# A change to a kernel

A Trainium2 kernel in raw Bass. Each change is traced through the code before it is run; then its result is given, and at the end why.

## The inputs

From the reference program:

~~~python
kernel_name = 'mk_seq_preln_d1_jaxref_r4_292138'
_drawn_inputs = setup_inputs
def setup_inputs(seed: int=0):
    np.random.seed(seed)
    _w = jnp.asarray
    def _L0_attn_setup():
        import jax, jax.numpy as jnp
        import numpy as np
        DIM = 256
        N_HEADS = 16
        HEAD_DIM = DIM // N_HEADS
        D_LATENT = 64
        B, T = (1, 1024)
        key = jax.random.key(seed)
        ks = jax.random.split(key, 6)
        s = 0.02
        return {'x': jax.random.normal(ks[0], (B, T, DIM), dtype=jnp.float32), 'W_DKV': jax.random.normal(ks[1], (DIM, D_LATENT), dtype=jnp.float32) * s, 'W_UK': jax.random.normal(ks[2], (D_LATENT, DIM), dtype=jnp.float32) * s, 'W_UV': jax.random.normal(ks[3], (D_LATENT, DIM), dtype=jnp.float32) * s, 'W_UQ': jax.random.normal(ks[4], (DIM, DIM), dtype=jnp.float32) * s, 'W_O': jax.random.normal(ks[5], (DIM, DIM), dtype=jnp.float32) * s}
    _L0_attn_in = _L0_attn_setup()
    def _L0_ffn_setup():
        import jax, jax.numpy as jnp
        import numpy as np
        D_MODEL = 256
        D_FF = 512
        NUM_EXPERTS = 8
        TOP_K = 2
        BATCH, SEQ = (2, 512)
        key = jax.random.key(seed)
        ks = jax.random.split(key, 5)
        s = 0.02
        x = jax.random.normal(ks[0], (BATCH, SEQ, D_MODEL), jnp.float32)
        Wr = jax.random.normal(ks[1], (D_MODEL, NUM_EXPERTS), jnp.float32) * s
        temp = jnp.ones((1,), jnp.float32)
        W1 = jax.random.normal(ks[2], (NUM_EXPERTS, D_MODEL, 2 * D_FF), jnp.float32) * s
        b1 = jnp.zeros((NUM_EXPERTS, 2 * D_FF), jnp.float32)
        W2 = jax.random.normal(ks[3], (NUM_EXPERTS, D_FF, D_MODEL), jnp.float32) * s
        b2 = jnp.zeros((NUM_EXPERTS, D_MODEL), jnp.float32)
        return {'x': x, 'Wr': Wr, 'temp': temp, 'W1': W1, 'b1': b1, 'W2': W2, 'b2': b2}
    _L0_ffn_in = _L0_ffn_setup()
    _d = {'L0_attn_x': _L0_attn_in['x'], 'L0_attn_W_DKV': _L0_attn_in['W_DKV'], 'L0_attn_W_UK': _L0_attn_in['W_UK'], 'L0_attn_W_UV': _L0_attn_in['W_UV'], 'L0_attn_W_UQ': _L0_attn_in['W_UQ'], 'L0_attn_W_O': _L0_attn_in['W_O'], 'L0_ffn_Wr': _L0_ffn_in['Wr'], 'L0_ffn_temp': _L0_ffn_in['temp'], 'L0_ffn_W1': _L0_ffn_in['W1'], 'L0_ffn_b1': _L0_ffn_in['b1'], 'L0_ffn_W2': _L0_ffn_in['W2'], 'L0_ffn_b2': _L0_ffn_in['b2']}
    _x0 = _d['L0_attn_x']
    _d['L0_attn_x'] = jax.random.normal(jax.random.fold_in(jax.random.key(seed), 1), (4, 1024, 256), dtype=_x0.dtype)
    del _x0
    return _d
def setup_inputs(seed=0):
    import zlib
    import numpy as np
    out = dict(_drawn_inputs(seed))
    spreads = {'L0_ffn_b1': (0.0, 0.8), 'L0_ffn_b2': (0.0, 0.8)}
    factors = {'L0_attn_W_DKV': 8.0,
     'L0_attn_W_UK': 8.0,
     'L0_attn_W_UV': 8.0,
     'L0_attn_W_UQ': 8.0,
     'L0_attn_W_O': 8.0,
     'L0_ffn_W1': 3.029,
     'L0_ffn_W2': 3.007}
    for name, (base, spread) in spreads.items():
        noise = np.random.default_rng([zlib.crc32(name.encode()), seed]).standard_normal(out[name].shape)
        drawn = base * np.exp(spread * noise) if base else spread * noise
        out[name] = jnp.asarray(drawn.astype(out[name].dtype))
    for name, factor in factors.items():
        out[name] = (out[name] * factor).astype(out[name].dtype)
    return out
~~~

## The kernel

This version passes the check below. Parts that the changes do not touch are left out, as marked.

~~~python
import math
from contextlib import ExitStack
import concourse.bass as bass
from concourse import mybir
F32 = mybir.dt.float32
F32R = mybir.dt.float32r
BF16 = mybir.dt.bfloat16
I32 = mybir.dt.int32
ALU = mybir.AluOpType
ACT = mybir.ActivationFunctionType
AX = mybir.AxisListType
P = 128
BATCH, SEQ, D = 4, 1024, 256
NTOK = BATCH * SEQ
DC = D // P
# ... lines 16 to 18 left out
NQUAD = BATCH * HEADS // QUAD
# ... lines 20 to 50 left out
def project_phase(nc, block, life, dram, stacks, room, x, w_dkv, w_uk, w_uv, w_uq):
    with ExitStack() as ctx:
# ... lines 53 to 56 left out
        def sem(name):
            return life.enter_context(nc.semaphore(name))
# ... lines 59 to 62 left out
        wuq = sb("a_wuq", [P, DC, D])
        wuk = sb("a_wuk", [LAT, D])
        wuq_rh = sb("a_wuq_rh", [P, DC, D])
        wuk_rh = sb("a_wuk_rh", [LAT, D])
        wuv = sb("a_wuv", [LAT, D])
        x_in = pair(sb, "a_x", [P, TPC, D])
# ... lines 69 to 75 left out
        xn = pair(sb, "a_xn", [P, TPC, D])
# ... lines 77 to 80 left out
        v_out = pair(sb, "a_v", [P, TPC, D])
# ... lines 82 to 117 left out
        def _(sp):
# ... lines 119 to 146 left out
            for n in range(NCHUNK):
                step(n)
                if n == STACKS_AT:
                    stored(NCHUNK // BATCH)
# ... lines 151 to 200 left out
        def _(act):
            def turned(n, c):
                act.wait_ge(xT_ps_ok, n + 1)
                nc.scalar.activation(xnT[c][:].rearrange("p c n -> p (c n)"), tv_ps[:], ACT.Copy).then_inc(xnT_ok, 1)
            def first(n, c, s):
                act.wait_ge(qk_ps_ok[s], n + 1)
                act.wait_ge(part_out[s][c], (rounds(n, c) + 1) * 16)
                nc.scalar.activation(part[s][c][:, :, (0, 2)[s], :], qk_ps[s][:], ACT.Copy).then_inc(part1_ok[s], 1)
            def second(n, c, s):
                act.wait_ge(rest_ok[s], n + 2)
                nc.scalar.activation(part[s][c][:, :, 1, :], rest[s][c][:], ACT.Copy).then_inc(part2_ok[s], 1)
            def leave_v(n, c):
                act.wait_ge(v_ps_ok, n + 1)
                act.wait_ge(v_st[c], (rounds(n, c) + 1) * 16)
                nc.scalar.activation(v_out[c][:].rearrange("p t d -> p (t d)"), tv_ps[:], ACT.Copy).then_inc(v_ok, 1)
# ... lines 216 to 272 left out
        def _(pe):
# ... lines 274 to 282 left out
            def step(n, c, left):
# ... lines 284 to 306 left out
                for t in range(TPC):
                    last = nc.tensor.matmul(tv_ps[:, t * D:(t + 1) * D], ckvT[:, t * P:(t + 1) * P], wuv[:],
# ... lines 309 to 330 left out
class Stacks:
# ... lines 332 to 347 left out
    def load(self, sp, g):
# ... lines 349 to 358 left out
        sp.dma_start(self.v[g % 2][:], self.dram["v"].rearrange("(b t p) d -> b p t d", b=BATCH, p=P)[
# ... lines 360 to 375 left out
W_COLS = W1_COLS + FC * D
# ... lines 377 to 439 left out
def attention_phase(nc, block, life, dram, stacks, projected, room, banks, route, weights):
# ... lines 441 to 460 left out
    def sem(name):
        return life.enter_context(nc.semaphore(name))
# ... lines 463 to 488 left out
    route.follow(place["turn", NQUAD - 1] % NM, prob_sc_ok, prob_ok, pv_ok, max_done, rows_ok, v_aug_ok, acc_out,
# ... lines 490 to 493 left out
    def _(sp):
# ... lines 495 to 505 left out
        for g in range(NQUAD + 2):
# ... lines 507 to 518 left out
            if g == NQUAD - 1:
                route.sync_first(sp)
            if g == NQUAD:
                route.sync_second(sp)
            if g >= 2:
                store(g - 2)
            if g in (8, 12, NQUAD - 1):
                route.denominators(sp, (8, 12, NQUAD - 1).index(g))
            if g in (11, 14):
                route.store_inverse(sp, (11, 14).index(g))
            if g == NQUAD:
                route.sync_third(sp)
# ... lines 531 to 533 left out
    def _(pool):
# ... lines 535 to 545 left out
        route.constants(pool)
        for unit in range(TOTAL):
# ... lines 548 to 551 left out
            if unit == ROOT_AT:
                route.inverse_root(pool)
            if unit in SCATTER_AT:
                n = SCATTER_AT.index(unit)
                route.first_scatter(pool, (2 * n, 2 * n + 1))
# ... lines 557 to 563 left out
    def _(dve):
# ... lines 565 to 586 left out
        for unit in range(TOTAL):
            g = unit // UNITS
            if unit in INVERT_AT:
                route.invert(dve, INVERT_AT.index(unit))
# ... lines 591 to 606 left out
    def _(act):
        def acc_copy(g, half):
# ... lines 609 to 611 left out
            nc.scalar.activation(ctx_out[g % 2][:, half * HALF:(half + 1) * HALF], acc_ps[:],
                                 ACT.Copy).then_inc(acc_out[half], 1)
        def rows_copy(g):
# ... lines 615 to 617 left out
            nc.scalar.activation(max_rows[g % 2][:], turned_ps(g), ACT.Copy).then_inc(rows_ok, 1)
        for unit in range(-LEAD, TOTAL):
# ... lines 620 to 628 left out
            if unit == POWER_AT:
                route.exponent(act, 0)
# ... lines 631 to 639 left out
    def _(pe):
# ... lines 641 to 703 left out
        for unit in range(TOTAL + LEAD + LAG):
            if turned_at(unit) is not None:
                max_rows_transposed(turned_at(unit))
            for n in range(unit * QUAD, (unit + 1) * QUAD):
# ... lines 708 to 711 left out
                if TOTAL <= unit < TOTAL + LEAD:
                    route.between(pe, n - TOTAL * QUAD)
# ... lines 714 to 716 left out
BT = SEQ // P
REGION = NTOK + P
ROW_W, ROW_ID, ROW = D, D + 1, D + 2
# ... lines 720 to 742 left out
class Route:
    def __init__(self, nc, life, early, freed, low, bias, banks, dram, x, w_o, w_r, temp, b_dram, weights, loaded,
                 second_row, out):
        def sem(name):
            return life.enter_context(nc.semaphore(name))
# ... lines 748 to 753 left out
        self.wo = freed("c_wo", [P, DC, D])
# ... lines 755 to 757 left out
        self.selectors = weights.raw[:, W_STAGES, 1, 0:BT * D].rearrange("p (t n) -> p t n", t=BT)
        self.x2 = [freed("c_x2_0", [P, BT, D])]
        self.scale = freed("c_scale", [P, DC, SEQ])
        self.x2.append(freed("c_x2_1", [P, BT, D]))
# ... lines 762 to 764 left out
        self.first_row = [early("c_first_row0", [P, BT, ROW]), low("c_first_row1", [P, BT, ROW])]
        self.second_row = [low("c_second_row0", [P, BT, ROW]), second_row]
# ... lines 767 to 805 left out
        self.second_weight = two(early, "r_second_weight", [P, BT])
        self.chosen = early("r_chosen", [P, EXPERTS, BT], BF16)
        self.before = early("r_before", [P, P], BF16)
# ... lines 809 to 841 left out
        self.step = sem("c_step")
# ... lines 843 to 849 left out
        self.copy_ok = sem("c_copy_ok")
# ... lines 851 to 858 left out
        self.first_in_slot = two(sem, "r_first_in_slot")
        self.second_in_slot = sem("r_second_in_slot")
        self.second_ok = sem("r_second_ok")
# ... lines 862 to 864 left out
        self.tables_ok = sem("r_tables_ok")
# ... lines 866 to 892 left out
    def heads_of(self, b):
        return self.heads[:] if b < BATCH - 1 else self.last_heads
    def load_heads(self, sp, b):
        if 0 < b < BATCH - 1:
            sp.wait_ge(self.proj_ok, b * PAIRS)
        context = self.dram["ctx"].rearrange("g (q s) n -> s (g q) n", s=2)[0]
        sp.dma_start(self.heads_of(b), context[b * D:(b + 1) * D, :].rearrange("(c p) n -> p c n", p=P)).then_inc(
# ... lines 900 to 938 left out
    def sync(self, sp):
# ... lines 940 to 947 left out
        sp.dma_start(self.out[NTOK:OUT_ROWS, :], pad_row[:, 0:D]).then_inc(self.spare_st, 16)
# ... lines 949 to 951 left out
        sp.wait_ge(self.second_in_slot, 16 * BT * 2)
# ... lines 953 to 959 left out
        for e in range(EXPERTS):
            first = sp.value_load(self.pad_slot[0:1, e:e + 1], min_val=0, max_val=EXPERTS * REGION - P)
            sp.dma_start(dram["rows"][bass.ds(first, P), :], pad_row[:]).then_inc(self.spare_st, 16)
    def rows_written(self, eng, batches):
        for p in range(2):
            eng.wait_ge(self.first_in_slot[p], 16 * BT * ((batches + 1 - p) // 2))
        eng.wait_ge(self.second_in_slot, 16 * BT * batches)
    def pads_written(self, eng):
        eng.wait_ge(self.spare_st, 16 * (2 + EXPERTS))
    def tokens_written(self, eng):
        for p in range(2):
            eng.wait_ge(self.x2_st[p], 16 * BATCH // 2)
    def constants(self, pool):
        nc = self.nc
        for tile, value in ((self.ident, 0.0), (self.before, 1.0), (self.ones, 1.0), (self.start, 0.0),
                            (self.ones_row, 1.0), (self.minus_half, -0.5)):
            nc.gpsimd.memset(tile[:], value).then_inc(self.zeroed, 1)
        pool.wait_ge(self.zeroed, 6)
        nc.gpsimd.affine_select(out=self.ident[:], in_=self.ident[:], compare_op=ALU.not_equal, fill=1.0, base=0,
                                pattern=[[-1, P]], channel_multiplier=1).then_inc(self.const_ok, 1)
        nc.gpsimd.affine_select(out=self.before[:], in_=self.before[:], compare_op=ALU.is_gt, fill=0.0, base=0,
                                pattern=[[1, P]], channel_multiplier=-1).then_inc(self.const_ok, 1)
        for tile, pattern, base0, by in ((self.order, [[0, BT], [-1, EXPERTS]], EXPERTS, 0),
                                         (self.token_f, [[P, BT]], 0, 1),
                                         (self.tile_index, [[1, TABLE]], 0, 0),
                                         (self.region, [[REGION, EXPERTS]], 0, 0),
                                         (self.apart[:, 0:1], [[0, 1]], -AHEAD_OF * REGION, 0),
                                         (self.apart[:, 1:SEGMENTS], [[0, EXPERTS]], REGION, 0)):
            nc.gpsimd.iota(tile[:], pattern, base=base0, channel_multiplier=by,
                           allow_small_or_imprecise_dtypes=True).then_inc(self.const_ok, 1)
    def inverse_root(self, pool):
        nc, var_eps, root, newton = self.nc, self.var_eps, self.root, self.newton
        pool.wait_ge(self.mean_var_ok, 1)
        nc.gpsimd.tensor_scalar(var_eps[:], self.mean_var[:, :, 1], EPS, None, ALU.add).then_inc(self.root_chain, 1)
        pool.wait_ge(self.root_chain, 1)
        nc.gpsimd.tensor_tensor(root[:], var_eps[:], self.minus_half[:], ALU.pow).then_inc(self.root_chain, 1)
        pool.wait_ge(self.root_chain, 2)
        nc.gpsimd.tensor_tensor(newton[:], root[:], root[:], ALU.mult).then_inc(self.root_chain, 1)
        pool.wait_ge(self.root_chain, 3)
        nc.gpsimd.tensor_tensor(newton[:], newton[:], var_eps[:], ALU.mult).then_inc(self.root_chain, 1)
        pool.wait_ge(self.root_chain, 4)
        nc.gpsimd.tensor_scalar(newton[:], newton[:], -0.5, 1.5, ALU.mult, ALU.add).then_inc(self.root_chain, 1)
        pool.wait_ge(self.root_chain, 5)
        nc.gpsimd.tensor_tensor(self.rstd[:], root[:], newton[:], ALU.mult).then_inc(self.rstd_ok, 1)
    def scatter(self, pool, b, k, row, done, these=range(BT)):
        pool.wait_ge(self.slot_ok, TOP * b + k + 1)
        for t in these:
            to = bass.IndirectOffsetOnAxis(ap=self.slot[b % 2][:, k, t:t + 1], axis=0)
            self.nc.gpsimd.indirect_dma_start(out=self.dram["rows"], out_offset=to, in_=row[:, t, :],
                                              in_offset=None).then_inc(done, 16)
    def first_scatter(self, pool, these):
        self.scatter(pool, 0, 0, self.first_row[0], self.first_in_slot[0], these)
    def gpsimd(self, pool):
        nc, pad_row = self.nc, self.pad_row
        pool.wait_ge(self.first_in_slot[0], 16 * BT)
        nc.gpsimd.tensor_copy(self.first_row[0][:, :, ROW_W], self.second_weight[0][:]).then_inc(self.second_ok, 1)
        pool.wait_ge(self.second_ok, 1)
        self.scatter(pool, 0, 1, self.first_row[0], self.second_in_slot)
        for p in range(2):
            pool.wait_ge(self.ctx_st[p], 32 * (NQUAD // 2))
        nc.gpsimd.memset(pad_row[:], 0.0).then_inc(self.zeroed, 1)
        pool.wait_ge(self.zeroed, 7)
        nc.gpsimd.iota(pad_row[:, ROW_ID:ROW].bitcast(I32), [[0, 1]], base=NTOK,
# ... lines 1023 to 1028 stand in the diff
            nc.gpsimd.tensor_copy(second_row[:, :, ROW_ID].bitcast(I32), self.token_id[b % 2][:]).then_inc(
                self.second_ok, 1)
            pool.wait_ge(self.second_ok, 2 * b + 1)
            pool.wait_ge(self.copy_ok, b)
            self.scatter(pool, b, 1, second_row, self.second_in_slot)
    def invert(self, dve, b):
        dve.wait_ge(self.den_in_ok[b % 2], 16 * (b // 2 + 1))
        if b:
            dve.wait_ge(self.inv_den_st, 16 * b)
        self.nc.vector.reciprocal(self.inv_den[:], self.den_in[b % 2][:]).then_inc(self.inv_den_ok, 1)
    def vector(self, dve):
        nc = self.nc
        done = [0]
        top, one_hot, rank, key = self.top, self.one_hot, self.rank, self.key
        start, base, place, running = self.start, self.base, self.place, self.running
        def then(ins):
            done[0] += 1
            ins.then_inc(self.step, 1)
            dve.wait_ge(self.step, done[0])
        def wide(ap, n=EXPERTS):
            return ap.unsqueeze(2).to_broadcast([P, ap.shape[1], n])
        def scale_heads(b):
            dve.wait_ge(self.heads_in_ok, 16 * (b + 1))
            dve.wait_ge(self.scale_in_ok, 16 * DC * (b + 1))
            for k in range(SCALES):
                half = slice(k // DC * CHUNK, (k // DC + 1) * CHUNK)
                nc.vector.tensor_tensor(self.heads[:, k % DC, half], self.heads[:, k % DC, half],
                                        self.scale[:, k % DC, half], ALU.mult).then_inc(self.heads_ok, 1)
        def scale_last_heads():
            heads = self.last_heads
            dve.wait_ge(self.heads_in_ok, 16 * BATCH)
            for k in range(SCALES):
                dve.wait_ge(self.spread_ok, k + 1)
                half = slice(k // DC * CHUNK, (k // DC + 1) * CHUNK)
                nc.vector.tensor_tensor(heads[:, k % DC, half], heads[:, k % DC, half], self.wide[k][:],
                                        ALU.mult).then_inc(self.heads_ok, 1)
        def residual(b):
            x2 = self.x2[b % 2]
            dve.wait_ge(self.x_in_ok[b % 2], 16 * (b // 2 + 1))
            for t in range(PAIRS):
                dve.wait_ge(self.proj_ok, b * PAIRS + t + 1)
                rows = x2[:, 2 * t:2 * t + 2, :]
                nc.vector.tensor_tensor(rows, rows, self.project_bank(b, t)[:].rearrange("p (i d) -> p i d", i=2),
                                        ALU.add).then_inc(self.x2_ok, 1)
                if t:
                    statistics(b, t - 1)
                if b == 2 and t == 1:
                    select_heads()
                    self.invert(dve, 3)
            last = statistics(b, PAIRS - 1)
            then(last)
        def select_heads():
            dve.wait_ge(self.pv_ok, TOTAL)
            columns = self.ident[:].rearrange("p (h t) -> p t h", t=BT).unsqueeze(3)
            nc.vector.tensor_copy(self.selectors.rearrange("p t (h d) -> p t h d", d=HD),
                                  columns.to_broadcast([P, BT, HEADS, HD])).then_inc(self.selectors_ok, 1)
        def statistics(b, t):
            dve.wait_ge(self.x2_ok, b * PAIRS + t + 1)
            for i in range(2):
                last = nc.vector.bn_stats(self.stats[:, 2 * t + i, :], self.x2[b % 2][:, 2 * t + i, :])
            return last
        def moments(b):
            for t in range(BT):
                last = nc.vector.bn_aggr(self.mean_var[:, t, :], self.stats[:, t, :])
# ... lines 1093 to 1098 left out
        def first_normalise():
            x2, row = self.x2[0], self.first_row[0]
            dve.wait_ge(self.rstd_ok, 1)
            for t in range(PAIRS + 1):
                if t < PAIRS:
                    for i in (2 * t, 2 * t + 1):
                        last = nc.vector.tensor_scalar(row[:, i, 0:D], x2[:, i, :], self.mean_var[:, i, 0:1],
# ... lines 1106 to 1144 left out
        def slots(b):
            first_row, power, total, token_f = self.first_row[b % 2], self.power, self.total, self.token_f
            if b == 3:
                dve.wait_ge(self.second_in_slot, 16 * BT * 2)
            then(nc.vector.tensor_tensor(base[:], self.region[:], start[:], ALU.add))
            nc.vector.tensor_copy(first_row[:, :, ROW_ID].bitcast(I32), token_f[:])
# ... lines 1151 to 1166 left out
            nc.vector.tensor_copy(first_row[:, :, ROW_W], total[:])
            nc.vector.tensor_tensor(self.second_weight[b % 2][:], power[:], total[:], ALU.mult)
# ... lines 1169 to 1197 left out
        def tables():
# ... lines 1199 to 1203 left out
            then(nc.vector.tensor_reduce(tiles[:, 1:SEGMENTS], experts_passed.rearrange("p n e -> p e n"), AX.X,
                                         ALU.add))
            then(nc.vector.tensor_tensor(tiles[:, 2:3], tiles[:, 2:3], tiles[:, 0:1], ALU.subtract))
            then(nc.vector.tensor_tensor_scan(self.tiles_end[:], self.ones_row[:, 0:SEGMENTS], tiles[:], 0.0, ALU.mult,
                                              ALU.add))
            then(nc.vector.scalar_tensor_tensor(out=self.jump[:], in0=tiles[:], scalar=-float(P), in1=self.apart[:],
                                                op0=ALU.mult, op1=ALU.add))
            then(nc.vector.tensor_tensor(passed[:], wide(tile_index[:], SEGMENTS),
                                         self.tiles_end[:].unsqueeze(1).to_broadcast([P, TABLE, SEGMENTS]),
                                         ALU.is_ge))
            then(nc.vector.tensor_reduce(tile_f[:], passed[:], AX.X, ALU.add))
            then(nc.vector.tensor_tensor(passed[:], passed[:],
                                         self.jump[:].unsqueeze(1).to_broadcast([P, TABLE, SEGMENTS]),
                                         ALU.mult))
            then(nc.vector.tensor_reduce(self.jumped, passed[0:1], AX.X, ALU.add))
            then(nc.vector.tensor_tensor(same[:], self.row_of_tile[:], self.jumped, ALU.add))
            then(nc.vector.tensor_scalar(self.tile_row[:], same[:], float(EXPERTS * REGION), None, ALU.min))
            dve.sem_inc(self.tile_row_ok, 1)
            then(nc.vector.tensor_scalar(same[:], tile_f[0:1, :], 0.0, 2.0, ALU.is_equal, ALU.mult))
            then(nc.vector.scalar_tensor_tensor(out=same[:], in0=tile_f[0:1, :], scalar=float(SEGMENTS - 1),
                                                in1=same[:], op0=ALU.min, op1=ALU.add))
            then(nc.vector.tensor_scalar(self.tile_expert[:], same[:], -1.0, None, ALU.add))
            nc.vector.tensor_copy(self.tiles_done[:], self.tiles_end[0:1, :])
            then(nc.vector.tensor_tensor(same[:, 1:TABLE], tile_f[0:1, 1:TABLE], tile_f[0:1, 0:TABLE - 1],
                                         ALU.is_equal))
            then(nc.vector.scalar_tensor_tensor(out=same[:, 1:TABLE], in0=tile_f[0:1, 1:TABLE],
                                                scalar=float(SEGMENTS - 1), in1=same[:, 1:TABLE], op0=ALU.is_le,
                                                op1=ALU.mult))
            nc.vector.tensor_scalar(same[:, 0:1], tile_f[0:1, 0:1], 0.0, None, ALU.mult)
            then(nc.vector.tensor_scalar(same[:, 1:TABLE], same[:, 1:TABLE], 1.0, None, ALU.mult))
            nc.vector.tensor_scalar(self.fresh[:], same[:], -16.0, 16.0, ALU.mult, ALU.add).then_inc(self.tables_ok, 1)
            dve.wait_ge(self.tables_ok, 1)
        dve.wait_ge(self.const_ok, 8)
        scale_heads(0)
        residual(0)
        moments(0)
        self.invert(dve, 2)
        dve.wait_ge(self.small_in, 48)
        then(nc.vector.reciprocal(self.inv_temp[:], self.temp_in[:]))
        first_normalise()
        scale_heads(1)
        choose(0)
        slots(0)
        residual(1)
        moments(1)
        scale_heads(2)
        shift(1)
        residual(2)
        moments(2)
        scale_last_heads()
        choose(1)
        slots(1)
        filled_by_two()
        shift(2)
        residual(3)
        moments(3)
        shift(3)
        choose(2)
        slots(2)
        full_tiles()
        choose(3)
        slots(3)
        pad_slots()
        tables()
# ... lines 1268 to 1277 stand in the diff
            nc.scalar.activation(self.second_row[b == 1][:, :, 0:D], self.first_row[b % 2][:, :, 0:D],
                                 ACT.Copy).then_inc(self.copy_ok, 1)
        def root(b):
            act.wait_ge(self.inv_var_ok, b)
            nc.scalar.activation(self.root[:], self.inv_var[:], ACT.Sqrt).then_inc(self.root_ok, 1)
        def normalise(b, evacuated):
            act.wait_ge(self.shift_ok, b)
            if b >= 2:
                act.wait_ge(self.first_in_slot[b % 2], 16 * BT * (b // 2))
                if b == 2:
                    act.wait_ge(self.second_in_slot, 16 * BT)
            for i in range(BT):
                last = nc.scalar.activation(self.first_row[b % 2][:, i, 0:D], self.x2[b % 2][:, i, :], ACT.Identity,
                                            bias=self.shift[:, i:i + 1], scale=self.rstd[:, i:i + 1])
                if i % 2:
                    last.then_inc(self.xn_ok, 1)
                    if i >= 3 and evacuated:
                        evacuate(b, i // 2 - 1)
            if evacuated:
                evacuate(b, PAIRS - 1)
        def evacuate(b, t):
            act.wait_ge(self.xnT_ps_ok, b * PAIRS + t + 1)
            nc.scalar.activation(self.xnT[t % 2][:].rearrange("p t c n -> p (t c n)"), self.turn_bank(b, t)[:],
                                 ACT.Copy).then_inc(self.xnT_ok, 1)
        act.wait_ge(self.pv_ok, TOTAL)
        root(1)
        normalise(1, True)
        self.exponent(act, 1)
        root(2)
        copy(1)
        normalise(2, True)
        root(3)
        normalise(3, False)
        self.exponent(act, 2)
        for t in range(PAIRS):
            evacuate(3, t)
        copy(2)
        self.exponent(act, 3)
    def narrow_bank(self, kind, b, t):
        return self.ring[NARROW.index((kind, b, t)) % len(self.ring)]
    def project_bank(self, b, t):
        return self.narrow_bank("project", b, t) if b < 2 else self.wide[t]
    def turn_bank(self, b, t):
        return self.turn_ps[t % 2] if b else self.narrow_bank("turn", 0, t)
    def narrow_free(self, pe, item):
        n = NARROW.index(item) - len(self.ring)
        if n >= 0:
            kind, b, t = NARROW[n]
            pe.wait_ge(self.x2_ok if kind == "project" else self.xnT_ok, b * PAIRS + t + 1)
    def project(self, pe, b, t):
        if b == 0 and t == 0:
            pe.wait_ge(self.small_in, 48)
        pe.wait_ge(self.heads_ok, b * SCALES + (2 * t * P // CHUNK + 1) * DC)
        if b < 2:
            self.narrow_free(pe, ("project", b, t))
        else:
            pe.wait_ge(self.x2_ok, (b - 1) * PAIRS + (t + 1 if b > 2 else PAIRS))
        for i in range(2):
            for c in range(DC):
                last = self.nc.tensor.matmul(self.project_bank(b, t)[:, i * D:(i + 1) * D],
                                             self.heads_of(b)[:, c, (2 * t + i) * P:(2 * t + i + 1) * P],
                                             self.wo[:, c, :], start=(c == 0), stop=(c == DC - 1))
        last.then_inc(self.proj_ok, 1)
    def turn(self, pe, b, t):
# ... lines 1342 to 1346 left out
        for i in range(2):
            for c in range(DC):
                last = self.nc.tensor.transpose(self.turn_bank(b, t)[:, (i * DC + c) * P:(i * DC + c + 1) * P],
                                                self.first_row[b % 2][:, 2 * t + i, c * P:(c + 1) * P],
# ... lines 1351 to 1382 left out
    def spread_inverse(self, pe, k):
        c = k % DC
        if k == 0:
            pe.wait_ge(self.selectors_ok, 1)
            pe.wait_ge(self.inv_den_ok, BATCH)
# ... lines 1388 to 1422 left out
def expert_phase(nc, block, life, route, weights, dram, room, banks, bias, loaded, out):
    def sb(name, shape, dt=F32):
        return room(name, shape, dt)
    def sem(name):
        return life.enter_context(nc.semaphore(name))
    ident, tile_expert, tile_row = route.ident, route.tile_expert, route.tile_row
    U, B = SLOT_UNROLL, ROW_BUFS
    LOOPS = (SLOT_TILES - SLOT_LEAD) // U
    rows = [sb(f"e_rows{n}", [P, ROW]) for n in range(B)]
    rowsT = [[sb(f"e_rowsT_{part}{n}", [P, D], F32R) for n in range(2)] for part in ("hi", "lo")]
    g_sum = [sb(f"e_g_sum{n}", [P, FF]) for n in range(2)]
    gate = [sb(f"e_gate{n}", [P, FF]) for n in range(2)]
    hidden = [sb(f"e_hidden{n}", [P, FF]) for n in range(2)]
    hiddenT = [[sb(f"e_hiddenT_{part}{n}", [P, FF], F32R) for n in range(2)] for part in ("hi", "lo")]
    token = [sb(f"e_token{n}", [P, 1], I32) for n in range(B)]
    y = [sb(f"e_y{n}", [P, D]) for n in range(B)]
    rowsT_ps = banks[0][:, 0:D]
    hiddenT_ps = banks[1]
    a_ps, g_ps = banks[2:4], banks[4:6]
    y_ps = [bank[:, 0:D] for bank in banks[6:8]]
    rows_ok = [sem(f"e_rows_ok{n}") for n in range(B)]
    rowsT_ps_ok = sem("e_rowsT_ps_ok")
    rowsT_hi_ok = sem("e_rowsT_hi_ok")
    rowsT_ok = sem("e_rowsT_ok")
    g_ok = sem("e_g_ok")
    a_ok = sem("e_a_ok")
    g_sum_ok = sem("e_g_sum_ok")
    a_sum_ok = sem("e_a_sum_ok")
    y_sum_ok = sem("e_y_sum_ok")
    gate_ok = sem("e_gate_ok")
    hidden_ok = sem("e_hidden_ok")
    hiddenT_ps_ok = sem("e_hiddenT_ps_ok")
    hiddenT_hi_ok = sem("e_hiddenT_hi_ok")
    hiddenT_ok = sem("e_hiddenT_ok")
    y_ps_ok = sem("e_y_ps_ok")
    y_ok = sem("e_y_ok")
    turn = sem("e_turn")
    added = [sem(f"e_added{n}") for n in range(2)]
    landed = sem("e_landed")
    load_turn = sem("e_load_turn")
    w1_ready = sem("e_w1_ready")
    w2_ready = sem("e_w2_ready")
    def steps(eng, step):
        for n in range(SLOT_LEAD):
            step(n, n, n)
        with eng.Fori(0, LOOPS) as it:
            for t in range(SLOT_LEAD, SLOT_LEAD + U):
                step(it * U + t, t, None)
        for n in range(SLOT_TILES, SLOT_TILES + 3):
            step(n, n, n)
    def cycle(n, c, back=0, of=B):
        if isinstance(n, int):
            return (n - back) // of
        return (n - c) // of + (c - back) // of
    def entry(table, n):
        return table[0:1, n:n + 1] if isinstance(n, int) else table[0:1, bass.ds(n, 1)]
    @block.sync
    def _(sp):
        def done(e):
            n = e - W_RING + 1
            return sp.value_load(route.tiles_done[0:1, n:n + 1], min_val=0, max_val=SLOT_TILES)
        sp.sem_inc(landed, 1)
        sp.wait_ge(weights.split_ok, EXPERTS * PIECES)
        sp.sem_inc(w1_ready, W_STAGES)
        sp.sem_inc(w2_ready, W_STAGES)
        route.rows_written(sp, BATCH - 1)
        sp.sem_inc(landed, 1)
        route.store_pads(sp)
        for layer in range(2):
            weights.load_parts(sp, W_STAGES, layer)
        route.rows_written(sp, BATCH)
        route.pads_written(sp)
        sp.sem_inc(landed, 1)
        sp.wait_ge(weights.parts_in[0], 32)
        sp.sem_inc(w1_ready, 1)
        sp.wait_ge(weights.parts_in[1], 32)
        sp.sem_inc(w2_ready, 1)
        for e in range(W_RING, EXPERTS):
            sp.wait_ge(a_ok, done(e) + 1)
            weights.load_parts(sp, e, 0)
            if e == EXPERTS - 1:
                sp.wait_ge(y_ps_ok, done(W_RING) + 1)
                weights.load_parts(sp, W_RING, 1)
            sp.wait_ge(weights.parts_in[0], 32 * (e - W_RING + 2))
            sp.sem_inc(w1_ready, 1)
        for e in range(W_RING, EXPERTS):
            if e > W_RING:
                sp.wait_ge(y_ps_ok, done(e) + 1)
                weights.load_parts(sp, e, 1)
            sp.wait_ge(weights.parts_in[1], 32 * (e - W_RING + 2))
            sp.sem_inc(w2_ready, 1)
    @block.gpsimd
    def _(pool):
        def add(n, c):
            looped = not isinstance(n, int)
            if looped or n >= 3:
                fresh = pool.value_load(entry(route.fresh, n), min_val=0, max_val=16)
            pool.wait_ge(y_ok, n + 1 + B)
            pool.sem_inc(turn, 1)
            if looped or n >= 2:
                pool.wait_ge(added[c % 2], cycle(n, c, 0, 2) * 16)
                pool.sem_inc(turn, 1)
            if looped or n >= 3:
                pool.wait_ge(added[(c - 1) % 2], cycle(n, c, 1, 2) * 16 + fresh)
                pool.sem_inc(turn, 1)
            elif n >= 1:
                pool.wait_ge(added[(n - 1) % 2], 16)
                pool.sem_inc(turn, 1)
            nc.gpsimd.indirect_dma_start(
                out=out, out_offset=bass.IndirectOffsetOnAxis(ap=token[c % B][:], axis=0), in_=y[c % B][:],
                in_offset=None, compute_op=ALU.add).then_inc(added[c % 2], 16)
        pool.wait_ge(route.tables_ok, 1)
        route.tokens_written(pool)
        route.pads_written(pool)
        for n in range(SLOT_LEAD):
            add(n, n)
        with pool.Fori(0, LOOPS) as it:
            for c in range(SLOT_LEAD, SLOT_LEAD + U):
                add(it * U + c, c)
        for n in range(2):
            pool.wait_ge(added[n], (SLOT_TILES - n + 1) // 2 * 16)
    @block.vector
    def _(dve):
        dve.sem_inc(y_ok, B)
        dve.wait_ge(loaded, 16 * 2 * EXPERTS)
        def rows_rest(n, c):
            dve.wait_ge(rowsT_hi_ok, n + 1)
            nc.vector.tensor_tensor(rowsT[1][c % 2][:], rowsT_ps, rowsT[0][c % 2][:].bitcast(F32),
                                    ALU.subtract).then_inc(rowsT_ok, 1)
        kept = {}
        def expert_of(n, c):
            if c not in kept:
                kept[c] = dve.value_load(entry(tile_expert, n), min_val=0, max_val=EXPERTS - 1)
            return kept[c]
        def bias_of(expert, layer, first, width):
            return bias[layer][:, bass.ds(expert, 1), first:first + width].rearrange("p e n -> p (e n)")
        def gated(n, c):
            expert = expert_of(n, c)
            dve.wait_ge(g_ok, n + 1)
            nc.vector.tensor_tensor(g_sum[c % 2][:], g_ps[c % 2][:], bias_of(expert, 0, FF, FF),
# ... lines 1563 to 1565 left out
                                    ALU.add).then_inc(a_sum_ok, 1)
            dve.wait_ge(a_sum_ok, n + 1)
            dve.wait_ge(gate_ok, n + 1)
            nc.vector.tensor_tensor(hidden[c % 2][:], hidden[c % 2][:], gate[c % 2][:],
                                    ALU.mult).then_inc(hidden_ok, 1)
        def hidden_rest(n, c):
            dve.wait_ge(hiddenT_hi_ok, n + 1)
            nc.vector.tensor_tensor(hiddenT[1][c % 2][:], hiddenT_ps[:], hiddenT[0][c % 2][:].bitcast(F32),
                                    ALU.subtract).then_inc(hiddenT_ok, 1)
        def biased(n, c):
            expert = expert_of(n, c)
            if not isinstance(n, int) or n >= B:
                dve.wait_ge(added[(c - B) % 2], (cycle(n, c, B, 2) + 1) * 16)
            nc.vector.tensor_copy(token[c % B][:], rows[c % B][:, ROW_ID:ROW].bitcast(I32))
            dve.wait_ge(y_ps_ok, n + 2)
            nc.vector.tensor_tensor(y[c % B][:], y_ps[c % 2], bias_of(expert, 1, 0, D),
                                    ALU.add).then_inc(y_sum_ok, 1)
        def step(n, c, value):
            if c == SLOT_LEAD:
                kept.clear()
            if value is None or 3 <= n < SLOT_TILES + 3:
                biased(n - 3, c - 3)
            kept.pop(c - 3, None)
            if value is None or 2 <= n < SLOT_TILES + 2:
                hidden_rest(n - 2, c - 2)
            if value is None or n + 1 < SLOT_TILES:
                rows_rest(n + 1, c + 1)
            if value is None or n < SLOT_TILES:
                gated(n, c)
        rows_rest(0, 0)
        steps(dve, step)
    @block.scalar
    def _(act):
        def level_of(n):
            return act.value_load(entry(route.tile_level, n), min_val=1, max_val=3)
        def load(n, c, level=None):
            act.wait_ge(y_ok, n + 1)
            act.wait_ge(landed, level_of(n) if level is None else level)
            act.sem_inc(load_turn, 1)
            row = act.value_load(entry(tile_row, n), min_val=0, max_val=EXPERTS * REGION)
            act.dma_start(rows[c % B][:], dram["rows"][bass.ds(row, P), :]).then_inc(rows_ok[c % B], 16)
        def rows_high(n, c):
            act.wait_ge(rowsT_ps_ok, n + 1)
            if not isinstance(n, int) or n >= 2:
                act.wait_ge(a_ok, n)
            nc.scalar.activation(rowsT[0][c % 2][:], rowsT_ps, ACT.Copy).then_inc(rowsT_hi_ok, 1)
        def silu(n, c):
            act.wait_ge(g_sum_ok, n + 1)
            nc.scalar.activation(gate[c % 2][:], g_sum[c % 2][:], ACT.Silu).then_inc(gate_ok, 1)
        def hidden_high(n, c):
            act.wait_ge(hiddenT_ps_ok, n + 1)
            if not isinstance(n, int) or n >= 2:
                act.wait_ge(y_ps_ok, n)
            nc.scalar.activation(hiddenT[0][c % 2][:], hiddenT_ps[:], ACT.Copy).then_inc(hiddenT_hi_ok, 1)
        def weighted(n, c):
            act.wait_ge(y_sum_ok, n + 1)
            nc.scalar.activation(y[c % B][:], y[c % B][:], ACT.Copy,
                                 scale=rows[c % B][:, ROW_W:ROW_W + 1]).then_inc(y_ok, 1)
        def step(n, c, value):
            if value is None or 2 <= n < SLOT_TILES + 2:
                hidden_high(n - 2, c - 2)
            if value is None or n + 1 < SLOT_TILES:
                rows_high(n + 1, c + 1)
            if value is None or 3 <= n < SLOT_TILES + 3:
# ... lines 1630 to 1637 stand in the diff
        levels = [level_of(n) for n in range(AHEAD)]
        route.rows_written(act, BATCH - 2)
        route.tokens_written(act)
        act.wait_ge(route.tile_row_ok, 1)
        for n in range(AHEAD):
            load(n, n, levels[n])
            if n == 1:
                rows_high(0, 0)
        steps(act, step)
        for n in range(SLOT_TILES, TABLE):
            act.wait_ge(rows_ok[n % B], (n // B + 1) * 16)
    @block.tensor
    def _(pe):
        def rows_turned(n, c):
            pe.wait_ge(rows_ok[c % B], (cycle(n, c) + 1) * 16)
            if not isinstance(n, int) or n >= 1:
                pe.wait_ge(rowsT_ok, n)
            for d in range(DC):
                last = nc.tensor.transpose(rowsT_ps[:, d * P:(d + 1) * P], rows[c % B][:, d * P:(d + 1) * P],
                                           ident[:])
            last.then_inc(rowsT_ps_ok, 1)
        kept = {}
        def expert_of(n, c):
            if c not in kept:
                kept[c] = pe.value_load(entry(tile_expert, n), min_val=0, max_val=EXPERTS - 1)
            return kept[c]
        def moving(slot, part, first, width):
            return weights.ring[:, bass.ds(slot, 1), part, first:first + width].rearrange("p e n -> p (e n)")
        def up(n, c, last_known, turn_next):
            expert = expert_of(n, c)
            slot = expert % W_RING
            pe.wait_ge(w1_ready, expert + 1)
            pe.wait_ge(rowsT_ok, n + 1)
            x_hi, x_lo = rowsT[0][c % 2], rowsT[1][c % 2]
            for out_ps, first, done in ((g_ps[c % 2], FF, g_ok), (a_ps[c % 2], 0, a_ok)):
                for d in range(DC):
                    at = d * 2 * FF + first
                    chunk = slice(d * P, (d + 1) * P)
                    nc.tensor.matmul(out_ps[:], x_hi[:, chunk], moving(slot, 0, at, FF), start=(d == 0), stop=False)
                    nc.tensor.matmul(out_ps[:], x_hi[:, chunk], moving(slot, 1, at, FF), start=False, stop=False)
                    last = nc.tensor.matmul(out_ps[:], x_lo[:, chunk], moving(slot, 0, at, FF), start=False,
                                            stop=(d == DC - 1))
                last.then_inc(done, 1)
                if done is g_ok and turn_next:
                    rows_turned(n + 1, c + 1)
                if done is g_ok and not last_known:
                    expert_of(n + 1, c + 1)
        def hidden_turned(n, c):
            pe.wait_ge(hidden_ok, n + 1)
            for f in range(FC):
                last = nc.tensor.transpose(hiddenT_ps[:, f * P:(f + 1) * P], hidden[c % 2][:, f * P:(f + 1) * P],
                                           ident[:])
            last.then_inc(hiddenT_ps_ok, 1)
        def down(n, c):
            expert = expert_of(n, c)
            slot = expert % W_RING
            if not isinstance(n, int) or n >= 2:
                pe.wait_ge(y_sum_ok, n - 1)
            pe.wait_ge(w2_ready, expert + 1)
            pe.wait_ge(hiddenT_ok, n + 1)
            h_hi, h_lo = hiddenT[0][c % 2], hiddenT[1][c % 2]
            for f in range(FC):
                at = W1_COLS + f * D
                chunk = slice(f * P, (f + 1) * P)
                nc.tensor.matmul(y_ps[c % 2], h_hi[:, chunk], moving(slot, 0, at, D), start=(f == 0), stop=False)
                nc.tensor.matmul(y_ps[c % 2], h_hi[:, chunk], moving(slot, 1, at, D), start=False, stop=False)
                last = nc.tensor.matmul(y_ps[c % 2], h_lo[:, chunk], moving(slot, 0, at, D), start=False,
# ... lines 1705 to 1720 left out
        pe.wait_ge(route.tables_ok, 1)
        steps(pe, step)
def build(nc, x, w_dkv, w_uk, w_uv, w_uq, w_o, w_r, temp, w1, b1, w2, b2, out):
    dram = {
        "q_parts": nc.dram_tensor("q_parts", [DC, PARTS, P, NTOK], BF16).ap(),
        "k_parts": nc.dram_tensor("k_parts", [DC, PARTS, P, NTOK], BF16).ap(),
        "v": nc.dram_tensor("v_rows", [NTOK, D], F32).ap(),
        "ctx": nc.dram_tensor("ctx_cols", [NQUAD, P, SEQ], F32).ap(),
        "den": nc.dram_tensor("ctx_dens", [BATCH * HEADS, SEQ], F32).ap(),
        "inv": nc.dram_tensor("ctx_invs", [BATCH * HEADS, SEQ], F32).ap(),
# ... lines 1731 to 1734 left out
    with ExitStack() as life:
        low = Room(nc, LOW, HIGH)
        weights = Weights(nc, life, low, dram, w1, w2)
        after = Room(nc, low.next, HIGH)
# ... lines 1739 to 1746 left out
        bias = [over_stacks("m_b1", [P, EXPERTS, 2 * FF]), over_stacks("m_b2", [P, EXPERTS, D])]
        second_row = over_stacks.beside("m_b1", "c_second_row1", [P, BT, ROW])
        early = Room(nc, end, HIGH - STACKS_BYTES)
        projected = project_phase(nc, block, life, dram, stacks, Room(nc, LOW, end), x, w_dkv, w_uk, w_uv, w_uq)
        banks = [life.enter_context(nc.psum_tensor(f"bank{n}", [P, HALF], F32)) for n in range(8)]
        route = Route(nc, life, early, freed, after, bias, banks, dram, x, w_o, w_r, temp, (b1, b2), weights,
                      loaded, second_row, out)
        attention_phase(nc, block, life, dram, stacks, projected, attention, banks, route, weights)
        assert attention.next <= end and after.next <= end
        block.sync(route.sync)
        block.gpsimd(route.gpsimd)
        block.vector(route.vector)
        block.scalar(route.scalar)
        block.tensor(route.tensor)
        room = Room(nc, upper.first["b_mask_max"], upper.first["b_v_aug0"])
        expert_phase(nc, block, life, route, weights, dram, room, banks, bias, loaded, out)
_INS = ["L0_attn_x", "L0_attn_W_DKV", "L0_attn_W_UK", "L0_attn_W_UV", "L0_attn_W_UQ", "L0_attn_W_O", "L0_ffn_Wr",
        "L0_ffn_temp", "L0_ffn_W1", "L0_ffn_b1", "L0_ffn_W2", "L0_ffn_b2"]
def kernel(**inputs):
# ... lines 1766 to 1774 left out
    args.append(nc.dram_tensor("out_dram", (OUT_ROWS, D), F32, kind="ExternalOutput").ap())
    build(nc, *args)
    r = _run(nc, [arrays], core_ids=[0])
    return r.results[0]["out_dram"][:NTOK].reshape(BATCH, SEQ, D)
~~~

## The check

Each version is built for the chip and then run in the instruction-level simulator with its race detector on. The run must end, and the outputs must be finite and agree with the reference within bounds. A version can fail by a data race, a semaphore race, a deadlock, NaN or inf, wrong values, a read of memory that it has not written, or a refusal by the build. The simulator fills memory that was never written with NaN and refuses most reads of bytes that still belong to an earlier tile. The race detector takes semaphore waits and drains, with what follows from them, as order. Queue order serves between TensorE's matmuls and transposes, except in the row-tile case below; on another engine it does not order a compute instruction's write after an earlier compute instruction's read, whatever the distance. It also counts as data races, when nothing orders them, two engines on one PSUM bank and 32-partition quadrant, reads included; two matmuls from different row tiles of one tiling mode into one bank and quadrant; and two Pool instructions in which different Q7 cores both read or both write the same 16 partitions, the cores being counted from each operand's start partition. A wait on an engine's compute instruction covers its earlier compute instructions. Most reads of SBUF or PSUM bytes last written under another tensor's name are refused, padding included.

## Change 1, to the kernel above

~~~diff
--- before.py
+++ after.py
@@ -1023,6 +1023,13 @@
                        channel_multiplier=1).then_inc(self.pad_row_ok, 1)
         for b in range(1, BATCH):
             self.scatter(pool, b, 0, self.first_row[b % 2], self.first_in_slot[b % 2])
+            if b == BATCH - 1:
+                pool.wait_ge(self.first_in_slot[1], 16 * BT * 2)
+                nc.gpsimd.tensor_copy(self.first_row[1][:, :, ROW_W], self.second_weight[1][:]).then_inc(self.second_ok,
+                                                                                                        1)
+                pool.wait_ge(self.second_ok, 2 * b)
+                self.scatter(pool, b, 1, self.first_row[1], self.second_in_slot)
+                break
             second_row = self.second_row[b == 1]
             pool.wait_ge(self.second_in_slot, 16 * BT * b)
             nc.gpsimd.tensor_copy(second_row[:, :, ROW_W], self.second_weight[b % 2][:]).then_inc(self.second_ok, 1)
@@ -1268,10 +1275,6 @@
     def exponent(self, act, b):
         act.wait_ge(self.gap_ok, b + 1)
         self.nc.scalar.activation(self.power[:], self.gap[:], ACT.Exp).then_inc(self.power_ok, 1)
-    def last_copy(self, act):
-        act.wait_ge(self.second_in_slot, 16 * BT * 3)
-        self.nc.scalar.activation(self.second_row[0][:, :, 0:D], self.first_row[1][:, :, 0:D],
-                                  ACT.Copy).then_inc(self.copy_ok, 1)
     def scalar(self, act):
         nc = self.nc
         def copy(b):
@@ -1630,8 +1633,6 @@
                 weighted(n - 3, c - 3)
             if value is None or n + AHEAD < TABLE:
                 load(n + AHEAD, c + AHEAD)
-            if c == 0:
-                route.last_copy(act)
             if value is None or n < SLOT_TILES:
                 silu(n, c)
         act.wait_ge(route.level_ok, 1)
~~~

### Trace

1. The hunks in order.
 - Hunk 1, Pool, `Route.gpsimd`: at b = 3, after the first-choice scatter, it waits `first_in_slot[1]` for 256 and writes column `ROW_W` of `first_row[1]` from `second_weight[1]`. It waits `second_ok` for 6, scatters `first_row[1]` under `second_in_slot`, and leaves the loop. The shared tail (wait on `second_in_slot`, two copies, wait on `copy_ok`, scatter from `second_row[0]`) no longer runs for b = 3.
 - Hunk 2: `last_copy` is deleted (ACT wait on `second_in_slot` for 384, read of `first_row[1]`, write of `second_row[0]`, `copy_ok` +1).
 - Hunk 3: its call at c == 0 in the expert ACT step is deleted.

2. Is 256 on `first_in_slot[1]` the full count? `scatter` issues BT = 8 DMAs of 16 each. Batch 1 gives 128 and batch 3 gives another 128, and `16 * BT * 2` is 256. Batch 1 is complete before batch 3 begins, because `normalise(3, False)` waits `first_in_slot[b % 2], 16 * BT * (b // 2)` = 128 before filling the row that batch 3 scatters. At 256 all first-choice reads of `first_row[1]` have therefore ended, and overwriting `ROW_W` does not disturb them.

3. Is the new copy legal and fed? Both tiles are SBUF with shape [P, BT], and both start at partition 0, so each Q7 core keeps its own 16 partitions. `second_weight[1]` is written in `slots(3)` by DVE. Pool has passed `slot_ok >= TOP * 3 + 0 + 1 = 7`. The increments of `slot_ok` are in omitted lines, but the old tail read `second_weight[b % 2]` after exactly that wait, so the read has not moved relative to its producer. The second scatter itself waits `slot_ok >= 8`.

4. Does `second_ok` count correctly? Batch 0 gives 1. Batch 1 gives two, making 3 (wait `2 * b + 1` = 3). Batch 2 makes 5 (wait 5). The new copy makes 6, and `2 * b` = 6. Before the scatter, then, the column write has completed; the count is exact.

5. Does the second scatter carry the right payload? Columns 0:D come from `normalise(3)` and `ROW_ID` from `first_row[:, :, ROW_ID].bitcast(I32), token_f[:]` in `slots(3)`. The second choice has the same token and the same normalised vector; only the weight differs. Batch 0 already uses this form with `first_row[0]`. Values stay right if every DMA lands before its reader.

6. Can the bytes of `first_row[1]` be reused while the second scatter reads them? It is allocated by `low("c_first_row1", ...)`, where `low` is the `after` room beyond the weights. The old `last_copy` read it from inside the expert phase, after the first row loads, so it was live that late. The expert room's exact bounds are not printed; no printed tile is shown claiming these bytes.

7. Removed waits on the copy path. With `last_copy` gone, `copy_ok` ends at 2. The remaining Pool waits are `copy_ok, b` for b = 1 and 2, fed by `copy(1)` and `copy(2)`. No printed wait needs 3. ACT loses a wait, and Pool no longer waits on ACT for b = 3, so no new cycle forms.

8. The other removed wait is `pool.wait_ge(self.second_in_slot, 16 * BT * b)`. Trips before the change:
 - b = 1: wait 128, then 8 scatters raising the count to 256.
 - b = 2: wait 256, then 8 scatters raising it to 384.
 - b = 3: wait 384, then 8 scatters raising it to 512.
 Each group on this one semaphore began only after the previous group had landed. After the change, b = 3 breaks before that line. The question is whether anything else makes Pool know that 384 was reached by batch 2 alone.

9. Candidate orderings. Pool waits `first_in_slot[1]` for 256, which is another semaphore raised by other DMAs; batch 2's second scatters raise `second_in_slot`. `slot_ok` comes from DVE, whose printed wait in `slots(3)` is `second_in_slot, 16 * BT * 2` = 256, the batch 1 level. `second_ok` is Pool's own copy. ACT's wait for 384 was in `last_copy` and is gone. The lines of `slots` left out cannot be read; the printed ones show no wait for 384 on the path to Pool.

10. Could issue order on the Pool queue substitute? The Trainium skill's page on DMA states that two DMAs through the same engine are not ordered, and that the completion semaphore is the ordering an author has. The same page says an SDMA engine's semaphore write follows its own earlier writes, which makes an actual early pass less likely on hardware when all 16 engines post. The check, however, takes semaphore waits as order, and a wait on the batch 3 first scatters is not a wait on batch 2's second scatters.

11. Does any consumer wait at an intermediate value? Yes: SP calls `route.rows_written(sp, BATCH - 1)`, ending in `eng.wait_ge(self.second_in_slot, 16 * BT * batches)` = 384. Batch 2 may stand at 368 with one increment of 16 outstanding while batch 3 raises the same semaphore, so 384 can be met by a batch 3 increment. SP then does `sp.sem_inc(landed, 1)`, and ACT loads level-2 rows from `dram["rows"]`. This is the shared-semaphore hazard the DMA page warns of: two DMAs in flight on one semaphore let a threshold pass before the earlier has landed.

12. Of the other thresholds on it, ACT's `rows_written(act, BATCH - 2)` at 256 stays safe, because Pool still waits 256 before batch 2. The final 512 is the full sum. Only 384 is ambiguous.

13. Weighing: counts, operands and payload of the new copy hold. The fault is structural: batch 2 and batch 3 second scatters share `second_in_slot` unordered, with a wait at 384 between them. A possible DRAM race on the rows follows from it, but the ambiguous wait comes first. The remaining doubt is whether the detector accepts order through the Pool DMA queue or an unprinted wait. The forecast is a semaphore race.

Verdict before the run: it fails with a semaphore race (chance of passing: 22 in 100).

### Result

The version failed with a data race.

~~~text
RaceCondition: Single-core race (core 0)
READ(m_tiles_done_711) without proper synchronization with prior op WRITE(m_tiles_done_711) which is DVE instruction #1788, but this READ is only synchronized with DVE instructions through #1772.
Prior Instruction I-11714 : DVE TensorCopy wait:S[c_step]>=159 out=[dt.int32@m_tiles_done_711_set:[[9, 1], [1, 9]]] in=[dt.float32@r_tiles_end_764_set:[[9, 1], [1, 9]]] 
Current Instruction I-12179 :  SP TensorLoad out=[R[SP_tmp_load_m_tiles_done_711_12178]] in=[dt.int32@m_tiles_done_711_set+1:[[9, 1], [1, 1]]] 
~~~

## Trying a fix

The DVE TensorCopy that writes `tiles_done` in `tables()` is #1788. SP loads element 1 of it in `done(e)`, ordered only through DVE #1772. SP never waits on `tables_ok`. Likely its order came from the 512 wait on `second_in_slot`: batch 3's second scatters waited `copy_ok` for 3, raised by `last_copy` after `rows_high(1, 1)`, which needed PE past `tables_ok`. Deleting `last_copy` and leaving the loop early cut that chain. SP needs its own wait before the first load; `tables_ok` is raised after the copy, and Pool and PE already use it. The same early exit drops Pool's wait for 384, so batch 3 can fill SP's 384 threshold before batch 2 has landed; step 11 holds there, and that wait must return.

~~~diff
--- before.py
+++ after.py
@@ -1025,4 +1025,5 @@
             self.scatter(pool, b, 0, self.first_row[b % 2], self.first_in_slot[b % 2])
             if b == BATCH - 1:
+                pool.wait_ge(self.second_in_slot, 16 * BT * b)
                 pool.wait_ge(self.first_in_slot[1], 16 * BT * 2)
                 nc.gpsimd.tensor_copy(self.first_row[1][:, :, ROW_W], self.second_weight[1][:]).then_inc(self.second_ok,
@@ -1497,4 +1498,5 @@
         route.pads_written(sp)
         sp.sem_inc(landed, 1)
+        sp.wait_ge(route.tables_ok, 1)
         sp.wait_ge(weights.parts_in[0], 32)
         sp.sem_inc(w1_ready, 1)
~~~

`tables_ok` rises once, on a DVE instruction behind the copy, so every `done(e)` load becomes ordered. It stands after the last `landed` increment and holds back none. Pool's 384 is the full sum of its three earlier groups, so it can be met, and batch 3's increments follow the counted ones. `last_copy` stays deleted. The remaining risk is another unprinted access that leaned on the removed chain; a pass is likely. Chance of passing: 85 in 100.

The patched version passed the check.

The pass confirms that the pair of waits satisfies the check; the patched version was not run on a chip. The `tables_ok` wait cures the reported race. The 384 wait adds more order than needed and takes back that small part of the change. "That wait must return" and "step 11 holds there" are false: Pool's 256 on `first_in_slot[1]` covers SWDGE DMAs issued after batch 2's second scatters, whose increments land earlier on each engine.

## Why change 1 failed

The check's rule decides: semaphore waits, with what follows from them, are order. Before the change SP's loads of `tiles_done` were ordered only through other engines, one chain being PE's wait on `tables_ok`, ACT's removed copy, then Pool's scatters, then SP's `route.rows_written(sp, BATCH)`. On a chip the read is equally unordered, and the Trainium skill's overview calls unsynchronised access a real hazard. A stale count could release a ring slot's weight load early; whether timing ever permits this was not run.

The trace in hindsight. Step 7 stopped short; what it states holds. It saw that "Pool no longer waits on ACT for b = 3" and tested only for a deadlock and for the waits on `copy_ok`. It did not ask which later reads relied on order passed through that wait. No step visited `return sp.value_load(route.tiles_done[0:1, n:n + 1]`, although SP's program prints no `tables_ok` wait, while Pool and PE each have one.

Steps 8 to 11 counted the thresholds correctly but found the wrong fault. The new `pool.wait_ge(self.first_in_slot[1], 16 * BT * 2)` orders the increments of batch 3's second scatters after those that SP's 384 wait counts, and an uncounted increment so ordered is safe. Its DMAs follow batch 2's second scatters on Pool. The DMA page says SWDGE posts from all 16 engines, and each semaphore write lands only after that engine's earlier writes. Step 10 cited the second rule and then set it aside. Its closing claim, step 11's "384 can be met by a batch 3 increment", step 12's "Only 384 is ambiguous" and step 13's claim that the two groups are unordered, with its forecast of a semaphore race, do not stand against these rules. The patched version restores the wait for 384 as well, so its pass does not test this point.

To carry over. When a copy is removed together with its semaphore wait, list everything that the wait ordered transitively, and check that each later reader of a table on another engine is still ordered after the table's producer, by its own wait or through others that remain.
